# A change to a kernel

A Trainium2 kernel in raw Bass. Each change is traced through the code before it is run; then its result is given, and at the end why.

## The inputs

From the reference program:

~~~python
kernel_name = 'mk_adaln_ffn_d1_seqx_r4_6cd185'
~~~

The reference program's inputs, by name, type and shape:

~~~text
x: float32 [64, 64, 1024]
itok_B_0_15: int32 [64]
L0_cond_weights: float32 [16, 64, 64]
L0_ffn_qweight: int32 [1024, 768]
L0_ffn_weight_scale: float32 [1024, 1]
L0_ffn_weight_zero_point: float32 [1024, 1]
L0_ffn_bias: float32 [1024]
~~~

## The kernel

This version passes the check below.

~~~python
from contextlib import ExitStack
import concourse.bass as bass
from concourse import mybir
ALU = mybir.AluOpType
ACT = mybir.ActivationFunctionType
F32 = mybir.dt.float32
F32R = mybir.dt.float32r
BF16 = mybir.dt.bfloat16
I32 = mybir.dt.int32
I16 = mybir.dt.int16
P = 128
WARMUP = 20
QCENTER = 32.0
QMASK = 63
QBITS = 6
def adaln_ffn(nc: bass.Bass, x, cond, weights, qweight, scale, zero, bias, out):
    B, C, K = x.shape
    NCOND, _, S = weights.shape
    N, KP = qweight.shape
    assert C == S == P // 2 and N == K
    G = KP // 3
    KT = K // P
    NT = N // P
    H = 2
    NH = N // H
    TILES = B // 2
    RING = 4
    LEAD = 2
    PAIRS = [(j, j + 1) for j in range(0, RING, 2)]
    LOADLEAD = LEAD + RING
    TRIPS = TILES // RING
    assert TILES % RING == 0
    x_rows = x.rearrange("b c k -> (b c) k")
    out_rows = out.rearrange("b s n -> (b s) n")
    with ExitStack() as ctx:
        def sb(name, shape, dt):
            return ctx.enter_context(nc.sbuf_tensor(name, shape, dt))
        def psum(name, shape, dt):
            return ctx.enter_context(nc.psum_tensor(name, shape, dt))
        def sem(name):
            return ctx.enter_context(nc.semaphore(name))
        ids = sb("ids", [1, B], I32)
        x_sb = sb("x_sb", [P, RING, K], F32)
        w_sb = sb("w_sb", [P, RING, P], F32)
        y_hi = sb("y_hi", [P, RING, KT, P], F32R)
        y_lo = sb("y_lo", [P, RING, KT, P], F32R)
        qT = sb("qT", [P, KT, N], F32R)
        q_raw = sb("q_raw", [P, NT, KP], I32)
        q_int = sb("q_int", [P, 2, G, 4], I16)
        q_bf = sb("q_bf", [P, 4, K], BF16)
        ident = sb("ident", [P, P], BF16)
        scale_bc = sb("scale_bc", [P, N], F32)
        bias_bc = sb("bias_bc", [P, N], F32)
        zs_bc = sb("zs_bc", [P, N], F32)
        xsum = sb("xsum", [P, RING], F32)
        ysum = sb("ysum", [P, RING], F32)
        warm = sb("warm", [P, 512], BF16)
        junk = sb("junk", [P, 2, K], BF16)
        resid = sb("resid", [P, RING, N], F32)
        o_sb = sb("o_sb", [P, 2, N], F32)
        y_ps = psum("y_ps", [P, 2, 2, KT, S], F32)
        o_ps = psum("o_ps", [P, H, NH], F32)
        ysum_ps = psum("ysum_ps", [P, 512], F32)
        qt_ps = psum("qt_ps", [P, KT, P], BF16)
        qt_banks = [qt_ps[:, :, :], o_ps[:, 1, :].bitcast(BF16).rearrange("p (t n) -> p t n", t=KT)]
        last_pieces = [(o_ps[:, 1, 0:NH // 2], NH, NH // 2),
                       (y_ps[:, 0, 0, :, :].rearrange("p t r -> p (t r)")[:, 0:NH // 2], NH + NH // 2, NH // 2)]
        ids_loaded = sem("ids_loaded")
        x_loaded = [sem(f"x_loaded{s}") for s in range(RING)]
        w_loaded = [sem(f"w_loaded{s}") for s in range(RING)]
        q_loaded = [sem(f"q_loaded{n}") for n in range(NT)]
        scale_loaded = sem("scale_loaded")
        zero_loaded = sem("zero_loaded")
        bias_loaded = sem("bias_loaded")
        w_zeroed = sem("w_zeroed")
        blank_ready = sem("blank_ready")
        ident_ready = sem("ident_ready")
        zs_part = sem("zs_part")
        q_part = sem("q_part")
        q_cast = sem("q_cast")
        qt_ps_ready = sem("qt_ps_ready")
        qt_ready = sem("qt_ready")
        warm_ready = sem("warm_ready")
        y_ps_ready = sem("y_ps_ready")
        y_hi_ready = sem("y_hi_ready")
        y_lo_ready = sem("y_lo_ready")
        xsum_ready = sem("xsum_ready")
        ysum_ps_ready = sem("ysum_ps_ready")
        ysum_ready = sem("ysum_ready")
        xbias_ready = sem("xbias_ready")
        resid_ready = sem("resid_ready")
        o_ps_ready = [sem(f"o_ps_ready{h}") for h in range(H)]
        scaled = [sem(f"scaled{h}") for h in range(H)]
        o_ready = [sem(f"o_ready{h}") for h in range(H)]
        o_stored = [[sem(f"o_stored{h}_{s}") for s in range(2)] for h in range(H)]
        block = ctx.enter_context(nc.Block())
        def x_arrived(eng, j, i):
            eng.wait_ge(x_loaded[j % RING], (i + j // RING + 1) * 16)
        @block.sync
        def _(sp):
            def load_x(j, i):
                t = i * RING + j
                sp.dma_start(x_sb[:, j % RING, :],
                             x_rows[bass.ds(t * P, P), :]).then_inc(x_loaded[j % RING], 16)
            def load_w(j, i):
                t = i * RING + j
                picked = [sp.value_load(ids[0:1, bass.ds(t * 2 + half, 1)], min_val=0, max_val=NCOND - 1)
                          for half in range(2)]
                for half in range(2):
                    rows = slice(half * S, (half + 1) * S)
                    sp.dma_start(w_sb[rows, j % RING, rows],
                                 weights[bass.ds(picked[half], 1), :, :].rearrange("a c s -> (a c) s")
                                 ).then_inc(w_loaded[j % RING], 16)
            def reload(j, i):
                old = i * RING + j - RING + 1
                sp.wait_ge(y_ps_ready, old * 2)
                sp.wait_ge(ysum_ps_ready, old)
                sp.wait_ge(xsum_ready, old)
                sp.wait_ge(xbias_ready, old)
                load_x(j, i)
                load_w(j, i)
            def store(j, i, h):
                t = i * RING + j
                sp.wait_ge(o_ready[h], t + 1)
                sp.dma_start(out_rows[bass.ds(t * P, P), h * NH:(h + 1) * NH],
                             o_sb[:, j % 2, h * NH:(h + 1) * NH]).then_inc(o_stored[h][j % 2], 16)
            def store_last():
                t = TILES - 1
                store(t % RING, t // RING, 0)
                for n, (_, col, width) in enumerate(last_pieces):
                    sp.wait_ge(o_ready[1], t + 1 + n)
                    sp.dma_start(out_rows[t * P:(t + 1) * P, col:col + width],
                                 o_sb[:, t % 2, col:col + width]).then_inc(o_stored[1][t % 2], 16)
            def load_q(n):
                sp.dma_start(q_raw[:, n, :], qweight[n * P:(n + 1) * P, :]).then_inc(q_loaded[n], 16)
            def load_row(dst, src, s):
                sp.dma_start(dst[:], src.partition_broadcast(P)).then_inc(s, 16)
            sp.dma_start(ids[:], cond.rearrange("(a b) -> a b", a=1)).then_inc(ids_loaded, 16)
            load_x(0, 0)
            load_q(0)
            load_q(1)
            sp.wait_ge(ids_loaded, 16)
            sp.wait_ge(w_zeroed, 1)
            load_w(0, 0)
            load_x(1, 0)
            load_q(2)
            load_q(3)
            load_w(1, 0)
            load_row(scale_bc, scale.rearrange("n a -> (n a)"), scale_loaded)
            load_x(2, 0)
            load_q(4)
            load_w(2, 0)
            for n in range(5, NT):
                load_q(n)
            load_row(zs_bc, zero.rearrange("n a -> (n a)"), zero_loaded)
            load_row(bias_bc, bias, bias_loaded)
            load_x(3, 0)
            load_w(3, 0)
            reload(4, 0)
            store(0, 0, 0)
            reload(5, 0)
            store(1, 0, 0)
            reload(6, 0)
            store(2, 0, 0)
            store(0, 0, 1)
            reload(7, 0)
            store(1, 0, 1)
            reload(8, 0)
            store(2, 0, 1)
            reload(9, 0)
            def step(pair, i, loads=True):
                if loads:
                    for j in pair:
                        reload(j + LOADLEAD, i)
                for j in pair:
                    for h in range(H):
                        store(j, i, h)
            for h in range(H):
                store(3, 0, h)
            with sp.Fori(1, TRIPS - 2) as i:
                for pair in PAIRS:
                    step(pair, i)
            step(PAIRS[0], TRIPS - 2)
            step(PAIRS[1], TRIPS - 2, loads=False)
            step(PAIRS[0], TRIPS - 1, loads=False)
            for h in range(H):
                store(2, TRIPS - 1, h)
            store_last()
            for h in range(H):
                for s in range(2):
                    stores = TILES // 2 + (len(last_pieces) - 1) * (h == 1 and s == (TILES - 1) % 2)
                    sp.wait_ge(o_stored[h][s], 16 * stores)
        @block.tensor
        def _(pe):
            def wait_mix(j, i):
                t = i * RING + j
                x_arrived(pe, j, i)
                pe.wait_ge(w_loaded[j % RING], (i + j // RING + 1) * 32)
                if not isinstance(t, int) or t >= 2:
                    pe.wait_ge(y_lo_ready, (t - 1) * 2)
            def mix(j, i):
                slot = j % RING
                Q = P // 2
                for kt in range(KT):
                    for part in range(2):
                        for half in range(2):
                            rows = slice(half * C, (half + 1) * C)
                            k0 = kt * P + part * Q
                            last = nc.tensor.matmul(y_ps[part * Q:(part + 1) * Q, j % 2, half, kt, :],
                                                    x_sb[rows, slot, k0:k0 + Q], w_sb[rows, slot, rows],
                                                    start=True, stop=True)
                            if kt == KT - 1 and part == 1:
                                last.then_inc(y_ps_ready, 1)
            def sum_y(j, i):
                t = i * RING + j
                slot = j % RING
                pe.wait_ge(w_loaded[slot], (i + j // RING + 1) * 32)
                pe.wait_ge(xsum_ready, t + 1)
                if not isinstance(t, int) or t >= RING:
                    pe.wait_ge(ysum_ready, t - RING + 1)
                nc.tensor.matmul(ysum_ps[:, slot:slot + 1], w_sb[:, slot, :], xsum[:, slot:slot + 1],
                                 start=True, stop=True).then_inc(ysum_ps_ready, 1)
            def transpose_q(n):
                pe.wait_ge(q_cast, n + 1)
                if n >= 2:
                    pe.wait_ge(qt_ready, n - 1)
                for kt in range(KT):
                    last = nc.tensor.transpose(qt_banks[n % 2][:, kt, :], q_bf[:, n % 4, kt * P:(kt + 1) * P],
                                               ident[:])
                last.then_inc(qt_ps_ready, 1)
            def linear(j, i, h):
                t = i * RING + j
                if h == 0:
                    pe.wait_ge(y_lo_ready, t * 2 + 2)
                if not isinstance(t, int) or t >= 1:
                    pe.wait_ge(scaled[h], t)
                products(o_ps[:, h, :], h * NH, NH, j % RING).then_inc(o_ps_ready[h], 1)
            def products(bank, col, width, slot):
                for kt in range(KT):
                    for part in (y_hi, y_lo):
                        last = nc.tensor.matmul(bank, part[:, slot, kt, :], qT[:, kt, col:col + width],
                                                start=(kt == 0 and part is y_hi),
                                                stop=(kt == KT - 1 and part is y_lo))
                return last
            def step(pair, i, mixes=True):
                if mixes:
                    for j in pair:
                        wait_mix(j + LEAD, i)
                    for j in pair:
                        sum_y(j + LEAD, i)
                    for j in pair:
                        mix(j + LEAD, i)
                for j in pair:
                    for h in range(H):
                        linear(j, i, h)
            pe.wait_ge(warm_ready, 1)
            for _ in range(WARMUP):
                nc.tensor.matmul(ysum_ps[:], warm[:, 0:P], warm[:], start=True, stop=True)
            wait_mix(0, 0)
            mix(0, 0)
            sum_y(0, 0)
            pe.wait_ge(ident_ready, 1)
            for n in range(NT // 2):
                transpose_q(n)
            wait_mix(1, 0)
            mix(1, 0)
            pe.wait_ge(qt_ready, NT // 2)
            linear(0, 0, 0)
            sum_y(1, 0)
            wait_mix(2, 0)
            mix(2, 0)
            sum_y(2, 0)
            transpose_q(4)
            transpose_q(5)
            linear(1, 0, 0)
            transpose_q(6)
            transpose_q(7)
            linear(2, 0, 0)
            wait_mix(3, 0)
            mix(3, 0)
            sum_y(3, 0)
            pe.wait_ge(qt_ready, NT)
            for j in range(3):
                linear(j, 0, 1)
                if j < LEAD:
                    wait_mix(j + RING, 0)
                    mix(j + RING, 0)
                    sum_y(j + RING, 0)
            for h in range(H):
                linear(3, 0, h)
            with pe.Fori(1, TRIPS - 1) as i:
                for pair in PAIRS:
                    step(pair, i)
            step(PAIRS[0], TRIPS - 1)
            for h in range(H):
                linear(RING - 2, TRIPS - 1, h)
            linear(RING - 1, TRIPS - 1, 0)
            pe.wait_ge(scaled[1], TILES - 1)
            for bank, col, width in last_pieces:
                products(bank, col, width, RING - 1).then_inc(o_ps_ready[1], 1)
        @block.scalar
        def _(act):
            def sum_x(j, i):
                x_arrived(act, j, i)
                if not isinstance(i, int) or i * RING + j >= RING:
                    act.wait_ge(ysum_ps_ready, i * RING + j - RING + 1)
                nc.scalar.activation(junk[:, j % 2, :], x_sb[:, j % RING, :], ACT.Copy,
                                     accum_out=xsum[:, j % RING:j % RING + 1]).then_inc(xsum_ready, 1)
            def high(j, i):
                t = i * RING + j
                for half in range(2):
                    act.wait_ge(y_ps_ready, t * 2 + half + 1)
                    cols = slice(half * S, (half + 1) * S)
                    nc.scalar.activation(y_hi[:, j % RING, :, cols], y_ps[:, j % 2, half, :, :],
                                         ACT.Copy).then_inc(y_hi_ready, 1)
            def copy_ysum(j, i):
                t = i * RING + j
                act.wait_ge(ysum_ps_ready, t + 1)
                if not isinstance(t, int) or t >= RING:
                    act.wait_ge(resid_ready, t - RING + 1)
                slot = j % RING
                nc.scalar.activation(ysum[:, slot:slot + 1], ysum_ps[:, slot:slot + 1],
                                     ACT.Copy).then_inc(ysum_ready, 1)
            def place_q(n):
                act.wait_ge(qt_ps_ready, n + 1)
                nc.scalar.activation(qT[:, :, n * P:(n + 1) * P], qt_banks[n % 2], ACT.Copy).then_inc(qt_ready, 1)
            sum_x(0, 0)
            high(0, 0)
            copy_ysum(0, 0)
            for n in range(NT // 2):
                place_q(n)
            high(1, 0)
            sum_x(1, 0)
            copy_ysum(1, 0)
            sum_x(2, 0)
            high(2, 0)
            copy_ysum(2, 0)
            place_q(4)
            place_q(5)
            sum_x(3, 0)
            place_q(6)
            place_q(7)
            high(3, 0)
            copy_ysum(3, 0)
            sum_x(4, 0)
            def step(pair, i, sums=True):
                for j in pair:
                    high(j + LEAD, i)
                for j in pair:
                    copy_ysum(j + LEAD, i)
                if sums:
                    for j in pair:
                        sum_x(j + 2 * LEAD, i)
            high(4, 0)
            copy_ysum(4, 0)
            sum_x(5, 0)
            high(5, 0)
            copy_ysum(5, 0)
            for t in range(6, 8):
                sum_x(t, 0)
            with act.Fori(1, TRIPS - 1) as i:
                for pair in PAIRS:
                    step(pair, i)
            step(PAIRS[0], TRIPS - 1, sums=False)
        @block.vector
        def _(dve):
            def unpack_q(n):
                dve.wait_ge(q_loaded[n], 16)
                words = q_raw[:, n, :].bitcast(I16).rearrange("p (g w e) -> p g w e", w=3, e=2)
                to = q_int[:, n % 2, :, :]
                if n >= 2:
                    dve.wait_ge(q_cast, n - 1)
                nc.vector.tensor_scalar(to[:, :, 0], words[:, :, 0, 0], QMASK, None,
                                        ALU.bitwise_and).then_inc(q_part, 1)
                nc.vector.tensor_scalar(to[:, :, 1], words[:, :, 0, 0], QBITS, QMASK,
                                        ALU.logical_shift_right, ALU.bitwise_and).then_inc(q_part, 1)
                nc.vector.tensor_scalar(to[:, :, 2:4], words[:, :, 1:3, 0], QMASK, None,
                                        ALU.bitwise_and).then_inc(q_part, 1)
                dve.wait_ge(q_part, 3 * (n + 1))
                if n >= 4:
                    dve.wait_ge(qt_ps_ready, n - 3)
                nc.vector.tensor_scalar(q_bf[:, n % 4, :], to.rearrange("p g j -> p (g j)"), QCENTER, None,
                                        ALU.subtract).then_inc(q_cast, 1)
            def low(j, i):
                t = i * RING + j
                for half in range(2):
                    dve.wait_ge(y_hi_ready, t * 2 + half + 1)
                    cols = slice(half * S, (half + 1) * S)
                    nc.vector.tensor_tensor(y_lo[:, j % RING, :, cols], y_ps[:, j % 2, half, :, :],
                                            y_hi[:, j % RING, :, cols].bitcast(F32),
                                            ALU.subtract).then_inc(y_lo_ready, 1)
            def residual(j, i):
                t = i * RING + j
                dve.wait_ge(xbias_ready, t + 1)
                dve.wait_ge(ysum_ready, t + 1)
                nc.vector.scalar_tensor_tensor(resid[:, j % RING, :], zs_bc[:], ysum[:, j % RING:j % RING + 1],
                                               resid[:, j % RING, :], ALU.mult, ALU.add).then_inc(resid_ready, 1)
            def scale_out(j, i, h):
                t = i * RING + j
                cols = slice(h * NH, (h + 1) * NH)
                dve.wait_ge(o_ps_ready[h], t + 1)
                if not isinstance(i, int):
                    dve.wait_ge(o_stored[h][j % 2], (i * (RING // 2) + j // 2) * 16)
                elif t >= 2:
                    dve.wait_ge(o_stored[h][j % 2], t // 2 * 16)
                nc.vector.tensor_tensor(o_sb[:, j % 2, cols], o_ps[:, h, :], scale_bc[:, cols],
                                        ALU.mult).then_inc(scaled[h], 1)
            def add_residual(j, i, h):
                t = i * RING + j
                cols = slice(h * NH, (h + 1) * NH)
                dve.wait_ge(scaled[h], t + 1)
                dve.wait_ge(resid_ready, t + 1)
                nc.vector.tensor_tensor(o_sb[:, j % 2, cols], o_sb[:, j % 2, cols],
                                        resid[:, j % RING, cols], ALU.add).then_inc(o_ready[h], 1)
            def finish(j, i, h):
                scale_out(j, i, h)
                add_residual(j, i, h)
            nc.vector.memset(warm[:], 0.0).then_inc(warm_ready, 1)
            for n in range(NT // 2):
                unpack_q(n)
            low(0, 0)
            low(1, 0)
            unpack_q(4)
            dve.wait_ge(scale_loaded, 16)
            scale_out(0, 0, 0)
            unpack_q(5)
            unpack_q(6)
            low(2, 0)
            unpack_q(7)
            scale_out(1, 0, 0)
            dve.wait_ge(zero_loaded, 16)
            nc.vector.tensor_scalar(zs_bc[:], zs_bc[:], -1.0, QCENTER, ALU.mult, ALU.add).then_inc(zs_part, 1)
            dve.wait_ge(zs_part, 1)
            nc.vector.tensor_tensor(zs_bc[:], zs_bc[:], scale_bc[:], ALU.mult).then_inc(zs_part, 1)
            dve.wait_ge(zs_part, 2)
            for j in range(3):
                residual(j, 0)
                if j == 2:
                    scale_out(j, 0, 0)
                add_residual(j, 0, 0)
            low(3, 0)
            for j in range(3):
                finish(j, 0, 1)
                if j < LEAD:
                    low(j + RING, 0)
            residual(3, 0)
            for h in range(H):
                finish(3, 0, h)
            def step(pair, i, lows=True):
                if lows:
                    for j in pair:
                        low(j + LEAD, i)
                for j in pair:
                    residual(j, i)
                    for h in range(H):
                        finish(j, i, h)
            with dve.Fori(1, TRIPS - 1) as i:
                for pair in PAIRS:
                    step(pair, i)
            step(PAIRS[0], TRIPS - 1)
            residual(2, TRIPS - 1)
            for h in range(H):
                finish(2, TRIPS - 1, h)
            residual(RING - 1, TRIPS - 1)
            finish(RING - 1, TRIPS - 1, 0)
            t = TILES - 1
            dve.wait_ge(o_stored[1][t % 2], t // 2 * 16)
            for n, (bank, col, width) in enumerate(last_pieces):
                cols = slice(col, col + width)
                dve.wait_ge(o_ps_ready[1], t + 1 + n)
                nc.vector.tensor_tensor(o_sb[:, t % 2, cols], bank, scale_bc[:, cols], ALU.mult).then_inc(scaled[1], 1)
                dve.wait_ge(scaled[1], t + 1 + n)
                nc.vector.tensor_tensor(o_sb[:, t % 2, cols], o_sb[:, t % 2, cols], resid[:, t % RING, cols],
                                        ALU.add).then_inc(o_ready[1], 1)
        @block.gpsimd
        def _(pool):
            nc.gpsimd.memset(w_sb[:], 0.0).then_inc(w_zeroed, 1)
            nc.gpsimd.memset(ident[:], 0.0).then_inc(blank_ready, 1)
            pool.wait_ge(blank_ready, 1)
            nc.gpsimd.affine_select(out=ident[:], in_=ident[:], compare_op=ALU.not_equal, fill=1.0, base=0,
                                    pattern=[[-1, P]], channel_multiplier=1).then_inc(ident_ready, 1)
            pool.wait_ge(bias_loaded, 16)
            def add_bias(j, i):
                x_arrived(pool, j, i)
                if not isinstance(i, int) or i * RING + j >= RING:
                    for h in range(H):
                        pool.wait_ge(o_ready[h], i * RING + j - RING + 1)
                nc.gpsimd.tensor_tensor(resid[:, j % RING, :], x_sb[:, j % RING, :], bias_bc[:],
                                        ALU.add).then_inc(xbias_ready, 1)
            for j in range(RING):
                add_bias(j, 0)
            with pool.Fori(1, TRIPS) as i:
                for j in range(RING):
                    add_bias(j, i)
_INS = ['x', 'itok_B_0_15', 'L0_cond_weights', 'L0_ffn_qweight', 'L0_ffn_weight_scale',
        'L0_ffn_weight_zero_point', 'L0_ffn_bias']
def kernel(**inputs):
    import numpy as _np
    import concourse.bacc as _bacc
    from concourse import mybir as _mybir
    from concourse.bass_utils import run_bass_kernel_spmd as _run
    nc = _bacc.Bacc("TRN2", target_bir_lowering=False, num_devices=1)
    arrays, args = {}, []
    for name in _INS:
        a = _np.ascontiguousarray(inputs[name])
        arrays[f"in_{name}_dram"] = a
        args.append(nc.dram_tensor(f"in_{name}_dram", a.shape, _mybir.dt.from_np(a.dtype), kind="ExternalInput").ap())
    args.append(nc.dram_tensor("out_0_dram", inputs["x"].shape, _mybir.dt.float32, kind="ExternalOutput").ap())
    adaln_ffn(nc, *args)
    r = _run(nc, [arrays], core_ids=[0])
    return r.results[0]["out_0_dram"]
~~~

## The check

Each version is built for the chip and then run in the instruction-level simulator with its race detector on. The run must end, and the outputs must be finite and agree with the reference within bounds. A version can fail by a data race, a semaphore race, a deadlock, NaN or inf, wrong values, a read of memory that it has not written, or a refusal by the build. The simulator fills memory that was never written with NaN and refuses most reads of bytes that still belong to an earlier tile.

## Change 1, to the kernel above

~~~diff
--- before.py
+++ after.py
@@ -62,6 +62,7 @@
         o_ps = psum("o_ps", [P, H, NH], F32)
         ysum_ps = psum("ysum_ps", [P, 512], F32)
         qt_ps = psum("qt_ps", [P, KT, P], BF16)
+        ysum_banks = [ysum_ps[:, :], qt_ps[:, :, :].bitcast(F32).rearrange("p t n -> p (t n)")]
         qt_banks = [qt_ps[:, :, :], o_ps[:, 1, :].bitcast(BF16).rearrange("p (t n) -> p t n", t=KT)]
         last_pieces = [(o_ps[:, 1, 0:NH // 2], NH, NH // 2),
                        (y_ps[:, 0, 0, :, :].rearrange("p t r -> p (t r)")[:, 0:NH // 2], NH + NH // 2, NH // 2)]
@@ -86,6 +87,7 @@
         y_lo_ready = sem("y_lo_ready")
         xsum_ready = sem("xsum_ready")
         ysum_ps_ready = sem("ysum_ps_ready")
+        ysum_half_ready = sem("ysum_half_ready")
         ysum_ready = sem("ysum_ready")
         xbias_ready = sem("xbias_ready")
         resid_ready = sem("resid_ready")
@@ -235,24 +237,40 @@
                 if not isinstance(t, int) or t >= 1:
                     pe.wait_ge(scaled[h], t)
                 products(o_ps[:, h, :], h * NH, NH, j % RING).then_inc(o_ps_ready[h], 1)
-            def products(bank, col, width, slot):
-                for kt in range(KT):
+            def products(bank, col, width, slot, kts=range(KT)):
+                for kt in kts:
                     for part in (y_hi, y_lo):
                         last = nc.tensor.matmul(bank, part[:, slot, kt, :], qT[:, kt, col:col + width],
                                                 start=(kt == 0 and part is y_hi),
                                                 stop=(kt == KT - 1 and part is y_lo))
                 return last
-            def step(pair, i, mixes=True):
+            def wait_pair(pair, i):
+                for j in pair:
+                    wait_mix(j + LEAD, i)
+                    pe.wait_ge(xsum_ready, i * RING + j + LEAD + 1)
+                pe.wait_ge(ysum_ready, i * RING + pair[0] + LEAD)
+            def sum_y_halves(j):
+                slot = j % RING
+                for half in range(2):
+                    rows = slice(half * C, (half + 1) * C)
+                    last = nc.tensor.matmul(ysum_banks[half][rows, slot:slot + 1], w_sb[rows, slot, rows],
+                                            xsum[rows, slot:slot + 1], start=True, stop=True)
+                    last.then_inc(ysum_half_ready, 1)
+            def step(pair, i, mixes=True, ahead=True):
                 if mixes:
                     for j in pair:
-                        wait_mix(j + LEAD, i)
+                        mix(j + LEAD, i)
                     for j in pair:
-                        sum_y(j + LEAD, i)
-                    for j in pair:
-                        mix(j + LEAD, i)
-                for j in pair:
-                    for h in range(H):
-                        linear(j, i, h)
+                        sum_y_halves(j + LEAD)
+                a, b = pair
+                for h in range(H):
+                    linear(a, i, h)
+                linear(b, i, 0)
+                pe.wait_ge(scaled[1], i * RING + b)
+                products(o_ps[:, 1, :], NH, NH, b % RING, range(KT - 1))
+                if ahead:
+                    wait_pair((a + LEAD, b + LEAD), i)
+                products(o_ps[:, 1, :], NH, NH, b % RING, range(KT - 1, KT)).then_inc(o_ps_ready[1], 1)
             pe.wait_ge(warm_ready, 1)
             for _ in range(WARMUP):
                 nc.tensor.matmul(ysum_ps[:], warm[:, 0:P], warm[:], start=True, stop=True)
@@ -286,12 +304,15 @@
                     wait_mix(j + RING, 0)
                     mix(j + RING, 0)
                     sum_y(j + RING, 0)
-            for h in range(H):
-                linear(3, 0, h)
+            linear(3, 0, 0)
+            pe.wait_ge(scaled[1], 3)
+            products(o_ps[:, 1, :], NH, NH, 3, range(KT - 1))
+            wait_pair(PAIRS[0], 1)
+            products(o_ps[:, 1, :], NH, NH, 3, range(KT - 1, KT)).then_inc(o_ps_ready[1], 1)
             with pe.Fori(1, TRIPS - 1) as i:
                 for pair in PAIRS:
                     step(pair, i)
-            step(PAIRS[0], TRIPS - 1)
+            step(PAIRS[0], TRIPS - 1, ahead=False)
             for h in range(H):
                 linear(RING - 2, TRIPS - 1, h)
             linear(RING - 1, TRIPS - 1, 0)
@@ -321,6 +342,16 @@
                 slot = j % RING
                 nc.scalar.activation(ysum[:, slot:slot + 1], ysum_ps[:, slot:slot + 1],
                                      ACT.Copy).then_inc(ysum_ready, 1)
+            def copy_ysum_halves(j, i):
+                t = i * RING + j
+                slot = j % RING
+                act.wait_ge(resid_ready, t - RING + 1)
+                for half in range(2):
+                    rows = slice(half * C, (half + 1) * C)
+                    act.wait_ge(ysum_half_ready, (t - 3 * LEAD) * 2 + half + 1)
+                    last = nc.scalar.activation(ysum[rows, slot:slot + 1], ysum_banks[half][rows, slot:slot + 1],
+                                                ACT.Copy)
+                last.then_inc(ysum_ready, 1)
             def place_q(n):
                 act.wait_ge(qt_ps_ready, n + 1)
                 nc.scalar.activation(qT[:, :, n * P:(n + 1) * P], qt_banks[n % 2], ACT.Copy).then_inc(qt_ready, 1)
@@ -347,7 +378,7 @@
                 for j in pair:
                     high(j + LEAD, i)
                 for j in pair:
-                    copy_ysum(j + LEAD, i)
+                    copy_ysum_halves(j + LEAD, i)
                 if sums:
                     for j in pair:
                         sum_x(j + 2 * LEAD, i)
~~~

### Trace

**Step 1. The hunks in order.**
- Hunk 1 adds `ysum_banks`: the `ysum_ps` bank, and `qt_ps` viewed as F32.
- Hunk 2 adds the semaphore `ysum_half_ready`.
- Hunk 3 gives `products` a `kts` range. It adds `wait_pair` and `sum_y_halves`, and reorders the PE `step` into mixes, half sums, linears, then a split last product with the next pair's waits inside it.
- Hunk 4 does the same split for tile 3, with `wait_pair(PAIRS[0], 1)` before the loop, and passes `ahead=False` to the last `step`.
- Hunk 5 adds `copy_ysum_halves` on the Scalar queue, waiting on `ysum_half_ready` and incrementing `ysum_ready`.
- Hunk 6 makes the Scalar `step` call it instead of `copy_ysum`.
- The sync, vector and gpsimd blocks are untouched.

**Step 2. Sizes and the new view.** The code transposes tiles 0 to 7, so NT = 8, N = K = 1024 and KT = 8. `qt_ps` is 8 × 128 × 2 = 2048 bytes, one bank. Its F32 view is [128, 8, 64], flattened to 512 columns. `y_ps` takes 2 × 2 × 8 × 64 × 4 = 8192 bytes, four banks. `o_ps` takes two banks and `ysum_ps` one. The total is eight as before, since the new name only aliases `qt_ps`.

**Step 3. Are the half matmuls legal?** Half 0 uses SBUF rows 0–63 and writes PSUM partitions 0–63. Half 1 uses rows 64–127 and writes partitions 64–127. The start partitions, 0 and 64, match tile positions that the Trainium skill's TensorE page allows. The stationary operand is F32 [64, 64] and the moving one F32 [64, 1], so contraction sizes agree. `w_sb` is block diagonal (load_w fills only the two diagonal blocks after the memset), so the halves give the same sums. The two row tiles write different banks, which avoids the row-tile collision.

**Step 4. Is the `qt_ps` bank free by then?** Its last readers are the `place_q` copies. PE passes `pe.wait_ge(qt_ready, NT)` before tile 3's linear, so all eight copies are complete before the first `sum_y_halves`. Each half matmul has `start=True`, so stale written-bits do no harm. That question closes.

**Step 5. The early wait for tiles 6 and 7.** `wait_pair(PAIRS[0], 1)` runs with j = 0 and 1.
- `wait_mix(2, 1)` has t = 6 and asks `y_lo_ready` ≥ 10. `wait_mix(3, 1)` asks ≥ 12.
- Vector issues `low` for tiles 0 to 5, twelve increments, before `finish(3, 0, h)`. It therefore does not need the unfinished `o_ps` group.
- `xsum_ready` ≥ 7 and ≥ 8 come from `sum_x(6, 0)` and `sum_x(7, 0)`, which wait on `ysum_ps_ready` ≥ 3 and ≥ 4.
- `ysum_ready` ≥ 4 + 0 + 2 = 6 comes from `copy_ysum` of tiles 0 to 5.

No cycle arises here. The last wait also shows that Scalar has finished reading `ysum_ps` before PE writes that bank again.

**Step 6. First loop trip, the copies.** For t = 6, `copy_ysum_halves(2, 1)` waits on `ysum_half_ready` ≥ (6 − 6) × 2 + 1 = 1, then 2. For t = 7 it waits for 3, then 4. PE alone increments, in the order tile 6 half 0, half 1, tile 7 half 0, half 1, so the counts match. `resid_ready` ≥ 3 and ≥ 4 are met by residuals 0 to 3. Only the second copy increments `ysum_ready`; the skill's PSUM page calls the Scalar queue strict FIFO, though it does not state outright that a later ACTIVATE's completion covers an earlier one's write. This remains a minor doubt.

**Step 7. Who still counts on `ysum_ps_ready`?** The old `step` called `sum_y(j + LEAD, i)`, whose matmul ended `.then_inc(ysum_ps_ready, 1)`. The new `step` calls `sum_y_halves`, which increments only `ysum_half_ready`. The remaining `sum_y` calls are the prologue ones: tiles 0, 1, 2, 3, then `sum_y(j + RING, 0)` for j = 0 and 1, tiles 4 and 5. The semaphore therefore ends at 6 for the whole run. Does any surviving wait ask for more?

**Step 8. The sync queue.** `reload` keeps `sp.wait_ge(ysum_ps_ready, old)` with `old = i * RING + j - RING + 1`.
- `reload(9, 0)`: old = 9 − 4 + 1 = 6, which is met.
- First loop trip, `step((0, 1), 1)`: `reload(0 + 6, 1)` has old = 4 + 6 − 4 + 1 = 7. The count is 6 and nothing can raise it.

The SP queue stops at that wait. Tile 10 is never loaded, and the stores of tiles 4 onward, which come after it on the same queue, are never issued. If the dynamic loop were empty, `step(PAIRS[0], TRIPS - 2)` would ask for 4 × (TRIPS − 2) + 3, which is at least 7 for any TRIPS of 3 or more.

**Step 9. The Scalar queue.** `sum_x` keeps `act.wait_ge(ysum_ps_ready, i * RING + j - RING + 1)`. In trip i = 1, the first pair calls `sum_x(4, 1)` and `sum_x(5, 1)`, asking for 5 and 6, both met. The second pair calls `sum_x(6, 1)`, asking for 4 + 6 − 4 + 1 = 7, never met. Scalar stops too, independently of SP. A middle trip, i = 5, would ask SP for 23 and Scalar for 21. The last trips would ask for more still.

**Step 10. Remaining places before the stop.** The mix of tile 6 overwrites `y_ps[:, 0]`; `y_lo_ready` ≥ 10 shows that tile 4's readers finished. The xsum slot 0 overwrite for tile 8 waits for `ysum_ps_ready` ≥ 5, tile 4's sum. The split product keeps one `start` at kt 0 and one `stop` at kt 7, and no other matmul touches `o_ps[:, 1]` between them. No race before the stop is found in these.

**Step 11. Weighing.** The starved `ysum_ps_ready` is certain on every schedule: six increments against a wait for seven, on two queues. The doubt about the first half copy is at most possible. New operands and bank aliasing look legal, so the build should accept the kernel, and the run should then stop with SP and Scalar waiting for ever.

Verdict before the run: it deadlocks (chance of passing: 2 in 100).

### Result

The version failed with a data race.

~~~text
PsumBankConflict: PSUM bank conflict (core 0): Activation READ(ysum_ps) and the earlier PE WRITE(ysum_ps) both use PSUM bank 6, partitions 0-31, and nothing orders them: the earlier instruction is PE instruction #477 and engine Activation is only synchronized with PE instructions through #475.
Prior Instruction I-1343 :  PE Matmult out=[dt.float32@ysum_ps_set+3:[[512, 64], [1, 1]]] in=[dt.float32@xsum_set+3:[[4, 64], [1, 1]], dt.float32@w_sb_set+384:[[512, 64], [1, 64]]] start_tensor_calc=True stop_tensor_calc=True tile_size=(64, 64) tile_position=(0, 0)  update:S[ysum_half_ready]++1
Current Instruction I-1960 : ACT Activation wait:S[ysum_half_ready]>=R[Activation_tmp_1957] out=[dt.float32@ysum_set+2:[[4, 64], [1, 1]]] in=[dt.float32@ysum_ps_set+2:[[512, 64], [1, 1]], 0, 1, 0] func=ActivationFunctionType.Copy 
~~~

## Trying a fix

The message sets the Activation read of `ysum_ps` column 2, tile 6's half 0, against PE #477, which writes column 3, tile 7's half 0, in bank 6; Activation is ordered only through #475. The new `step` issues `mix` before `sum_y_halves`, so `high` no longer proves that the pair's sums are finished, and `act.wait_ge(ysum_half_ready, (t - 3 * LEAD) * 2 + half + 1)` passes after one half. Here a copy can wait for both tiles' sums. Steps 7 to 9 also hold: `ysum_ps_ready` stops at 6 while `reload` and `sum_x` ask for 7. Counting each tile's last half on `ysum_ps_ready`, and letting the copies wait there for the pair, mends both without touching the other queues.

~~~diff
--- before.py
+++ after.py
@@ -88,5 +88,4 @@
         xsum_ready = sem("xsum_ready")
         ysum_ps_ready = sem("ysum_ps_ready")
-        ysum_half_ready = sem("ysum_half_ready")
         ysum_ready = sem("ysum_ready")
         xbias_ready = sem("xbias_ready")
@@ -256,5 +255,5 @@
                     last = nc.tensor.matmul(ysum_banks[half][rows, slot:slot + 1], w_sb[rows, slot, rows],
                                             xsum[rows, slot:slot + 1], start=True, stop=True)
-                    last.then_inc(ysum_half_ready, 1)
+                last.then_inc(ysum_ps_ready, 1)
             def step(pair, i, mixes=True, ahead=True):
                 if mixes:
@@ -347,7 +346,7 @@
                 slot = j % RING
                 act.wait_ge(resid_ready, t - RING + 1)
+                act.wait_ge(ysum_ps_ready, t + 2 - j % 2)
                 for half in range(2):
                     rows = slice(half * C, (half + 1) * C)
-                    act.wait_ge(ysum_half_ready, (t - 3 * LEAD) * 2 + half + 1)
                     last = nc.scalar.activation(ysum[rows, slot:slot + 1], ysum_banks[half][rows, slot:slot + 1],
                                                 ACT.Copy)
~~~

Tiles 6 and 7 raise `ysum_ps_ready` to 7 and 8, and both copies wait for 8, so #477 precedes either read. Later PE writes wait for `ysum_ready` 8. `reload` and `sum_x` get their counts again. The sums precede the pair's linears, so the longer wait closes no cycle. One increment must cover both halves; `mix` already relies on that PE order. A hidden fault in later loop trips is the remaining risk, a modest one. Chance of passing: 88 in 100.

The patched version passed the check.

The run confirms that the pair's copies are ordered after its sums and that the loop ends; the patched version was not run on a chip. The patch cures both faults. Half 0 of tile 6's and tile 7's copies now also waits for tile 7's half 1, in another bank, which this conflict did not require. Running `sum_y_halves` before `mix` should mend the order on PE but leave the starvation; that was not run. "Steps 7 to 9 also hold" is too wide: step 9's "independently of SP" is false, since `sum_x(6, 1)` first waits for tile 10's load.

## Why change 1 failed

The deciding rule, in the message and on the Trainium skill's PSUM page, is that a bank and quadrant shared by two engines needs ordering, even at disjoint columns. The original `step` ran both sums before both mixes, so Scalar's `high` waits on `y_ps_ready` covered the sums, because matmuls complete in program order.

For the starved semaphore the rule is that every wait on a count needs an increment that is still issued.

A chip could be harmed: the page measures TensorE write against ScalarE read in one bank and quadrant as `PSUM_COLLISION`, with wrong reads. That this kernel collides is not run.

The trace in hindsight. Step 6's counts are right, but its check is incomplete. It matched `ysum_half_ready` 1, 2, 3, 4 and asked only whether each copy's own sum was done, not what PE could be writing meanwhile. Step 5's line on Scalar having finished with `ysum_ps` covers only the boundary between pairs. Step 10's list of remaining places leaves out the pair's sums and copies, so finding no race "in these" did not clear the run up to the stop. The diff shows the moved `mix(j + LEAD, i)` ahead of the sums, and Scalar's `step` shows `high` before `copy_ysum_halves`. Step 3 considered collisions between row tiles only.

The starvation of steps 7 and 8 is sound by the printed arithmetic: six increments against a wait for 7. Its end is not run, because the race stopped the run first. Step 9 has one slip: `sum_x(6, 1)` calls `x_arrived` before its `ysum_ps_ready` wait, and tile 10 is never loaded, so Scalar would stop there because SP has stopped, not independently of it. Tiles 6 and 7 are loaded in the prologue, so their copies are able to run before the stop. Step 11's verdict, a deadlock, is therefore false for this run: the race in those copies came first. Its "at most possible" doubt was about another matter, the first half copy.

The patched version lacks the starvation, since `last.then_inc(ysum_ps_ready, 1)` feeds the semaphore. It keeps the single `ysum_ready` increment after the second half copy, and the check accepted it, so step 6's doubt about the first half copy was no fault there.

To carry over. When matmuls are moved past one another, list which waits ordered another engine's accesses to each PSUM bank and quadrant against every matmul that writes there, on one side or the other, including those that write a neighbouring tile's columns. A deadlock that follows later does not outrank a race on work already able to run.
